# A change to a kernel

A Trainium2 kernel in Tile for eight cores. Each change is traced through the code before it is run; then its result is given, and at the end why.

## The inputs

From the reference program:

~~~python
kernel_name = 'mk_cond_resid_d1_seqx_r4_1c5ae6'
~~~

The reference program's inputs, by name, type and shape, before any split over the cores:

~~~text
x: bfloat16 [128, 64, 256]
cond_1024: bfloat16 [128, 256]
L0_cond_w_q: bfloat16 [256, 256]
L0_cond_b_q: bfloat16 [256]
L0_cond_w_k: bfloat16 [256, 256]
L0_cond_b_k: bfloat16 [256]
L0_cond_w_v: bfloat16 [256, 256]
L0_cond_b_v: bfloat16 [256]
L0_cond_w_o: bfloat16 [256, 256]
L0_cond_b_o: bfloat16 [256]
L0_cond_w_f1: bfloat16 [256, 1024]
L0_cond_b_f1: bfloat16 [1024]
L0_cond_w_f2: bfloat16 [1024, 256]
L0_cond_b_f2: bfloat16 [256]
L0_cond_w_ada: bfloat16 [256, 1536]
L0_cond_b_ada: bfloat16 [1536]
~~~

## The kernel

This version passes the check below. Parts that the changes do not touch are left out, as marked.

~~~python
import math
import numpy as np
import concourse.bass as bass
from concourse import mybir
from concourse.libnrt import PhysicalAddress, logical_to_physical_core_id
from concourse.masks import make_identity
from concourse.replica_groups import get_dma_mask_from_physical
AF = mybir.ActivationFunctionType
ALU = mybir.AluOpType
AX = mybir.AxisListType
BF = mybir.dt.bfloat16
F32 = mybir.dt.float32
D, H, HD, FF = 256, 16, 16, 1024
NT, NG, GT = 8, 4, 2
EPS = 1e-7
R = math.atanh(float(np.float32(1.0 - 1e-5)))
def _beta(a, b):
    return math.exp(math.lgamma(a) + math.lgamma(b) - math.lgamma(a + b))
BETA = _beta(HD / 2, 0.5) / _beta(D / 2, 0.5)
P0 = "D Ds E F Fs res"
P1 = "D Ds E F Fs res xs hs0 sqv"
P2 = "D Ds E res xs hs0 sqv"
P3 = "xs hs0 sqv"
BIAS = {}
def input_shard_spec():
    ax = ("core_a", "core_b", "hbm")
    return {"x": (ax, None, None), "cond_1024": (ax, None)}
class Lazy:
    def __init__(self, vb, shape_ap, chain):
        self.vb, self.shape_ap, self.chain = vb, shape_ap, chain
    def __getitem__(self, k):
        return Lazy(self.vb, self.shape_ap[k], self.chain + [("__getitem__", (k,), {})])
    def _via(self, m, a, k):
        return Lazy(self.vb, getattr(self.shape_ap, m)(*a, **k), self.chain + [(m, a, k)])
    def rearrange(self, *a, **k):
        return self._via("rearrange", a, k)
    def unsqueeze(self, *a):
        return self._via("unsqueeze", a, {})
    def to_broadcast(self, *a):
        return self._via("to_broadcast", a, {})
    def real(self):
        ap = self.vb.tile
        for m, a, k in self.chain:
            ap = getattr(ap, m)(*a, **k)
        return ap
class VBank:
    def __init__(self, kind, shape, dt, turn):
        self.kind, self.shape, self.dt, self.turn = kind, shape, dt, turn
        self.tile = None
class Op:
    __slots__ = ("eng", "m", "a", "k", "grp", "cost", "deps", "outs", "ndep", "ready", "tail", "vbs", "i", "fin", "hook", "cols", "weight", "key", "stage", "cfg", "tag", "alt")
SWITCH_NS = 109.0
FILL_COLS = 256
class Clock:
    TICK, ENTRY, SLOW, FAST, RATE, CAP = 3413.0, 3060.0, 0.84, 0.515, 1.25, 300.0
    def __init__(self):
        self.count, self.credit, self.at = {}, 0.0, 0.0
    def ns_per_column(self, t):
        return self.FAST if self.count.get(int((t - 1446.0) // self.TICK) - 1, 0.0) >= self.ENTRY else self.SLOW
    def done(self, t, cols):
        k = int((t - 1446.0) // self.TICK)
        self.count[k] = self.count.get(k, 0.0) + cols
        self.credit = min(self.credit - self.RATE * (t - self.at), self.CAP) + cols
        self.at = t
    def wanted(self, t0, t1):
        short = self.RATE * (t1 - self.at) - min(self.credit, self.CAP)
        room = (t1 - t0) * 0.9 / (self.ns_per_column(t0) * FILL_COLS)
        return max(0, int(min(short / FILL_COLS, room)))
class Order:
    LAT = {"PE": 200.0, "DVE": 135.0, "ACT": 150.0, "POOL": 90.0, "SP": 0.0}
    def __init__(self):
        self.ops, self.grp, self.log, self.when, self.stage = [], 0.0, {}, {}, "0"
        self.stream, self.turns, self.taken = "ada", {}, {}
    def turn(self, kind):
        k = (self.stream, kind)
        self.turns[k] = self.turns.get(k, -1) + 1
        return k, self.turns[k]
    @staticmethod
    def region(ap):
        if isinstance(ap, Lazy):
            return id(ap.vb), None
        t = ap.tensor
        key = t.name
        try:
            dims = [list(z) for z in ap.ap]
            p0, pn = ap.start_partition, ap.partition_size
            row = max(int(dims[0][0]), 1)
            f0 = int(ap.offset) % row
            f1 = f0 + sum(int(st) * (int(c) - 1) for st, c in dims[1:]) + 1
            return key, (p0, p0 + pn, f0, f1)
        except Exception:
            return key, (0, 128, 0, 1 << 30)
    def operands(self, m, a, k):
        def is_ap(v):
            return isinstance(v, Lazy) or (hasattr(v, "tensor") and hasattr(v, "ap"))
        outs, ins_ = [], []
        a = list(a)
        for n, v in k.items():
            if is_ap(v):
                (outs if n in ("out", "accum_out") else ins_).append(v)
        if "out" not in k:
            outs.append(a[0])
            a = a[1:]
        ins_ += [v for v in a if is_ap(v)]
        return outs, ins_
    @staticmethod
    def cost(eng, m, outs, ins_, k):
        def n(ap):
            ap = ap.shape_ap if isinstance(ap, Lazy) else ap
            r = 1
            for z in ap.shape[1:]:
                r *= int(z)
            return r
        def psum(ap):
            return isinstance(ap, Lazy)
        def bf(ap):
            return (ap.vb.dt if isinstance(ap, Lazy) else ap.dtype) == BF
        o = outs[-1] if outs else None
        full = max([n(z) for z in outs] + [n(z) for z in ins_])
        if eng == "PE":
            return max(14.0, n(outs[0]) * 0.52)
        if eng == "SP":
            return 50.0
        anyp = any(psum(z) for z in outs + ins_)
        allbf = all(bf(z) for z in outs + ins_ if n(z) > 1)
        if eng == "ACT":
            aps = sum(1 for z in (k.get("scale"), k.get("bias")) if z is not None and not isinstance(z, float))
            return 93 * aps + (max(95.0, 50 + 0.835 * full) if anyp else max(95.0, 90 + 0.85 * full)) + (93 if "accum_out" in k else 0)
        if eng == "POOL":
            return 60 + 0.9 * full if m == "memset" else 146 + (1.88 if m == "tensor_tensor" else 4.0) * full
        if m == "reciprocal":
            return 66 + 6.3 * full
        aps = sum(1 for z in ins_ if n(z) == 1)
        if m == "tensor_scalar" and allbf and not anyp and full > 8:
            return 65 + 65 * aps + 0.26 * full
        if m in ("tensor_tensor", "tensor_mul", "tensor_add", "tensor_sub") and allbf and not anyp:
            return 68 + 0.52 * full
        return 68 + 1.04 * full
    def add(self, eng, real, m, a, k, alt=None, tag=None):
        outs, ins_ = self.operands(m, a, k)
        op = Op()
        op.eng, op.m, op.a, op.k, op.grp, op.hook = eng, getattr(real, m), a, k, self.grp, None
        f = k.pop("cost_scale", 1.0) if "cost_scale" in k else 1.0
        op.cost = f * self.cost(eng, m, outs, ins_, k)
        if eng == "PE":
            full = outs[0].shape_ap if isinstance(outs[0], Lazy) else outs[0]
            op.cols = float(np.prod([int(z) for z in full.shape[1:]]))
            rows = ins_[0].shape_ap if isinstance(ins_[0], Lazy) else ins_[0]
            op.weight = op.cols * int(rows.shape[0]) / 128.0
            op.cols *= f
            up = lambda z: 32 if z <= 32 else 64 if z <= 64 else 128
# ... lines 152 to 157 left out
        op.deps, op.outs, op.i, op.stage = set(), [], len(self.ops), self.stage
# ... lines 159 to 184 left out
    def lat(self, d, o):
        if d.eng == o.eng:
            return 0.0 if d.eng in ("PE", "SP") else self.LAT[d.eng] - 5.0
        if d.eng == "SP":
            return 2200.0
        return self.LAT[d.eng]
    def plan(self, period, banks, bias):
        ops = self.ops
# ... lines 193 to 210 left out
        while todo:
            best = None
            lowest = min([slots[i] for i in range(banks) if not used[i]], default=None)
            for e, lst in ready.items():
# ... lines 215 to 217 left out
                for op in lst:
                    st = start[op.i]
                    if st < fe:
                        st = fe
                    if e == "PE" and op.cfg != cfg and st < fe + SWITCH_NS:
                        st = fe + SWITCH_NS
                    if st > lo + 40.0:
                        continue
                    ok = True
                    for vb in op.vbs:
                        if vb not in held:
                            if lowest is None or taken.get(vb.turn[0], 0) != vb.turn[1]:
                                ok = False
                                break
                            if lowest > st:
                                st = lowest
                    if ok and st <= lo + 40.0:
                        cand.append((st, op))
                        if st < lo:
                            lo = st
                if not cand or (best is not None and lo >= best[0]):
                    continue
                best = min(((c, o) for c, o in cand if c <= lo + 40.0), key=lambda z: (z[1].key, z[1].i))
            assert best is not None, "no instruction can be issued"
            st, op = best
            cost = op.cost
            if op.eng == "PE":
                t0 = max(free["PE"], 2500.0)
                count = clock.wanted(t0, st) if st > t0 else 0
                if count:
                    seq.append((None, banks, count))
                    ns = clock.ns_per_column(t0) * FILL_COLS
                    for j in range(count):
                        clock.done(t0 + ns * (j + 1), FILL_COLS)
                    st = max(st, t0 + ns * count + (SWITCH_NS if op.cfg != (128, 128) else 0.0))
                cfg = op.cfg
                cost = max(14.0 if op.cols != 1 else 26.0, op.cols * clock.ns_per_column(st))
                clock.done(st + cost, op.weight)
            new = []
            for vb in op.vbs:
                if vb not in held:
                    i = min((i for i in range(banks) if not used[i]), key=lambda i: slots[i])
                    used[i] = True
                    taken[vb.turn[0]] = vb.turn[1] + 1
                    held[vb] = i
                    new.append((vb, i))
            seq.append((op, new, st))
            fin = st + cost
            end = max(end, fin)
            free[op.eng] = fin
            ready[op.eng].remove(op)
            todo -= 1
            for vb in op.vbs:
                left[vb] -= 1
                freed[vb] = max(freed.get(vb, 0.0), fin + self.LAT[op.eng])
                if left[vb] == 0:
                    used[held[vb]] = False
                    slots[held[vb]] = freed[vb]
            for o in op.outs:
                start[o.i] = max(start[o.i], fin + self.lat(op, o))
                ndep[o.i] -= 1
                if ndep[o.i] == 0:
                    ready[o.eng].append(o)
        return end, seq
    def run(self, period, banks, make, fill, pooled=(), bias=lambda op: 0.0):
        for op in self.ops:
            if op.alt and (op.grp, op.tag) in pooled:
                op.eng, op.m, op.a, op.k, op.cost = op.alt
        for op in self.ops:
            for d in op.deps:
                if op.grp == 1 and d.grp == 0 and d.stage in "EF" and type(op.grp) is int: print("XDEP", op.stage, op.eng, op.m.__name__, d.stage, d.eng, d.m.__name__, [self.region(z) for z in self.operands(op.m.__name__, op.a, op.k)[0]], [self.region(z) for z in self.operands(d.m.__name__, d.a, d.k)[0]])
        for op in reversed(self.ops):
            op.tail = op.cost + max([self.lat(op, z) + z.tail for z in op.outs], default=0.0)
        end, seq = self.plan(period, banks, bias)
        for op, new, count in seq:
            if op is None:
                fill(new, count)
                continue
            for vb, i in new:
                vb.tile = make(vb, i)
            conv = lambda v: v.real() if isinstance(v, Lazy) else v
            op.m(*[conv(v) for v in op.a], **{n: conv(v) for n, v in op.k.items()})
            if op.hook:
                op.hook()
class Either:
    def __init__(self, order, dve, pool):
        self.order, self.dve, self.pool, self.tag = order, dve, pool, None
    def at(self, tag):
        self.tag = tag
        return self
    def __getattr__(self, m):
        tag = self.tag
        return lambda *a, **k: self.order.add("DVE", self.dve, m, a, k, ("POOL", getattr(self.pool, m), a, k), tag)
class Eng:
    def __init__(self, order, name, real):
        self.order, self.name, self.real_engine = order, name, real
    def __getattr__(self, m):
        return lambda *a, **k: self.order.add(self.name, self.real_engine, m, a, k)
def kernel(tc, ins, outs):
    nc = tc.nc
    od = Order()
    V, S, G, PE = Eng(od, "DVE", nc.vector), Eng(od, "ACT", nc.scalar), Eng(od, "POOL", nc.gpsimd), Eng(od, "PE", nc.tensor)
    SP = Eng(od, "SP", nc.sync)
    VG = Either(od, nc.vector, nc.gpsimd)
# ... lines 322 to 326 left out
    dr = tc.tile_pool(name="dr", bufs=1, space=bass.MemoryType.DRAM)
    with cst as C, psc as PS, dr as DR:
        def copy(tag, dst, src):
            od.add("ACT", nc.scalar, "copy", (dst, src), {}, ("DVE", nc.vector.tensor_copy, (dst, src), {}), tag)
        def mm(out_, lhsT, rhs, start, stop=True, f=1.0):
            PE.matmul(out_, lhsT, rhs, start=start, stop=stop, skip_group_check=True, cost_scale=f)
        recv = [C.tile([128, 7, GT, D], BF, name=f"recv{g}") for g in range(NG)]
        def vbank(kind, shape, dt):
            n = int(np.prod(shape[1:]))
            ax = " ".join("abcd"[: len(shape) - 1])
            like = recv[0][:].rearrange("p a b c -> p (a b c)")[0 : shape[0], 0:n].rearrange(f"p ({ax}) -> p {ax}", **dict(zip("abcd", shape[1:])))
            return Lazy(VBank(kind, shape, dt, od.turn(kind)), like, [])
        def bank(shape, dt=F32):
            return vbank("mm", shape, dt)
        LONG = ("hb0", "sbq", "sbk", "nx0", "nx1", "keo", "wv0", "xh2", "hb3", "wv1", "fv")
        class Work:
            def __init__(self, pre, ways):
                self.pre, self.ways, self.have = pre, ways, {}
            def tile(self, shape, dt, name, ways=None):
                n = f"{self.pre}{name}_{self.g % (NG if name in LONG else ways or self.ways)}"
                if n not in self.have:
                    self.have[n] = C.tile(shape, dt, name=n)
                return self.have[n]
        K, M = Work("k", 2), Work("m", 4)
        K.g = M.g = 0
        POOLED = set()
# ... lines 353 to 355 left out
        def load(tile, src, q=nc.sync, us=0.4, fixed=None):
            q.dma_start(out=tile, in_=src)
            arrive[0] += us * 1000.0
            od.when[tile.tensor.name] = fixed or arrive[0] + 1300.0
        fold = "(c p) f -> p c f"
        cond = C.tile([16, D], BF, name="cond")
        load(cond[:], ins["cond_1024"][:, :], nc.scalar, 0.0, 3600.0)
        xt = [C.tile([128, GT, D], BF, name=f"xt{g}") for g in range(NG)]
        xf = ins["x"][:, :, :].rearrange("(t b) s d -> (b s) t d", b=2)
        load(xt[0][:], xf[:, 0:GT])
        wada = [C.tile([128, 2, 512], BF, name=f"wada{j}") for j in range(3)]
        wsrc = w["w_ada"][:, :].rearrange(fold, p=128)
        load(wada[0][:], wsrc[:, :, 0:512], us=0.8)
        bada = C.tile([16, 6, D], BF, name="bada")
# ... lines 370 to 372 left out
        W = {}
        for n in "qk":
            W[n] = C.tile([128, 2, D], BF, name="w" + n)
            load(W[n][:], w["w_" + n][:, :].rearrange(fold, p=128))
        bqkvo = C.tile([128, 4, D], BF, name="bqkvo")
        nc.vector.memset(bqkvo[:], 0.0)
        Brow = {n: bqkvo[:, i] for i, n in enumerate("qkvo")}
        load(xt[1][:], xf[:, GT : 2 * GT])
        for n in "v":
            W[n] = C.tile([128, 2, D], BF, name="w" + n)
# ... lines 383 to 387 left out
        for n in "o":
            W[n] = C.tile([128, 2, D], BF, name="w" + n)
# ... lines 390 to 392 left out
        w1 = C.tile([128, 2, FF], BF, name="w1")
        load(w1[:], w["w_f1"][:, :].rearrange(fold, p=128), us=1.6)
        w2 = C.tile([128, 8, D], BF, name="w2")
        load(w2[:], w["w_f2"][:, :].rearrange(fold, p=128), us=1.6)
        b1r = C.tile([8, 128], BF, name="b1r")
        load(b1r[:], w["b_f1"][:].rearrange("(c p) -> c p", p=128), us=0.1)
        warm = C.tile([128, 256], BF, name="warm")
        nc.vector.memset(warm[:], 0.0)
        bias2 = C.tile([128, D], BF, name="bias2")
        nc.vector.memset(bias2[:], 0.0)
        load(bias2[1:2], w["b_f2"][:].unsqueeze(0), us=0.1)
        ident = C.tile([128, 128], BF, name="ident")
        make_identity(nc, ident[:])
        od.when[ident[:].tensor.name] = 2500.0
        sel = C.tile([128, 16, 64], BF, name="sel")
        S.copy(sel[:], ident[:, 0:16].unsqueeze(2).to_broadcast([128, 16, 64]))
        hind = C.tile([128, 8], BF, name="hind")
        hind32 = C.tile([128, 8], F32, name="hind32")
        V.tensor_reduce(hind32[:], ident[:].rearrange("p (a d) -> p a d", d=16), AX.X, ALU.add)
        V.tensor_copy(hind[:], hind32[:])
        mask = C.tile([128, 2], F32, name="mask")
        V.tensor_reduce(mask[:], hind32[:].rearrange("p (a b) -> p b a", b=2), AX.X, ALU.add)
        hflat = C.tile([128, 6 * 136], BF, name="hflat")
# ... lines 416 to 421 left out
        selv = C.tile([128, 2, 8], BF, name="selv")
        V.tensor_copy(selv[:], ident[:, 32:48].rearrange("p (a r) -> p r a", r=2))
        expE = C.tile([128, 4, 8, 16], BF, name="expE")
        S.copy(expE[:].rearrange("p i a d -> p (i a) d"), ident[:, 0:32].unsqueeze(2).to_broadcast([128, 32, 16]))
        facs = [C.tile([128, GT * 128], BF, name=f"fac{i}") for i in range(2)]
        for i in range(2):
            G.memset(facs[i][:], 0.0)
        pm4 = C.tile([128, 4], F32, name="pm4")
        V.tensor_reduce(pm4[:], ident[:].rearrange("p (g j) -> p j g", j=32)[:, 0:4], AX.X, ALU.add)
        selp = C.tile([128, 2, 2, 64], BF, name="selp")
        S.copy(selp[:].rearrange("p f r k -> p (f r) k"), pm4[:].unsqueeze(2).to_broadcast([128, 4, 64]))
        ones = C.tile([128, 128], BF, name="ones")
        G.memset(ones[:], 1.0)
        vaug = [C.tile([128, 4, 8, 17], BF, name=f"vaug{g}") for g in range(NG)]
        for g in range(NG):
            G.memset(vaug[g][:, :, :, 16:17], BETA)
        negm = [C.tile([128, GT, 4, 32], BF, name=f"negm{i}") for i in range(NG)]
        for i in range(NG):
            G.memset(negm[i][:], 0.0)
        ip = [C.tile([128, GT, 128], BF, name=f"ip{i}") for i in range(NG)]
# ... lines 442 to 446 left out
        condT = C.tile([128, 2, 16], BF, name="condT")
        V.tensor_copy(condT[:], ct_ps[:])
        ada = C.tile([128, 6, D], BF, name="ada")
# ... lines 450 to 458 left out
        adr = [DR.tile([16, 2, D], BF, name=f"adr{j}") for j in range(3)]
        tab = {}
        for n, j in (("sc1", 1), ("gm", 2), ("sc2", 4), ("gl", 5)):
            if j != 5:
                SP.dma_start(out=adr[j // 2][:], in_=ada[0:16, j // 2 * 2 : j // 2 * 2 + 2])
            tab[n] = C.tile([128, NT, D], BF, name="tab" + n)
# ... lines 465 to 467 left out
        od.stage = "R"
        bst = C.tile([128, NT, 6], F32, name="bst")
        mv = C.tile([128, NT, 2], F32, name="mv")
        uid = [0]
        def small(n, name, pool=None):
            uid[0] += 1
            return C.tile([128, n], F32, name=f"s_{name}_{uid[0]}")
# ... lines 475 to 497 left out
        qx, x2, Bx = (C.tile([128, NT], F32, name=z) for z in ("qx", "x2", "Bx"))
        mx = mv[:, :, 0]
        xh = [C.tile([128, GT, D], BF, name=f"xh{g}") for g in range(NG)]
# ... lines 501 to 517 left out
        od.grp = 0.7
        row_stats(1, NG)
        od.grp = 0
        od.stage = "W"
        od.stream, od.grp = "ffn", 1.0
        w1T = C.tile([128, 8, D], BF, name="w1T")
# ... lines 524 to 530 left out
        b1c = C.tile([128, 8], BF, name="b1c")
        V.tensor_copy(b1c[:], ps[:])
        gram = C.tile([128, 2, D], BF, name="gram")
        w12 = C.tile([128, 2, D], BF, name="w12")
        w1b = C.tile([128, 2], BF, name="w1b")
        for k in range(2):
            blk = slice(k * 128, k * 128 + 128)
            pg, pw = bank([128, D]), bank([128, D])
            for c in range(8):
                mm(pg[:, k * 128 :], w1T[:, c, blk], w1T[:, c, k * 128 :], start=c == 0, stop=c == 7)
            for c in range(8):
                mm(pw[:], w1T[:, c, blk], w2[:, c], start=c == 0, stop=c == 7)
            copy(f"gr{k}", gram[:, k, k * 128 :], pg[:, k * 128 :])
            if k == 0:
                pt = bank([128, 128], BF)
                PE.transpose(pt[:], gram[:, 0, 128:], ident[:])
                V.tensor_copy(gram[:, 1, 0:128], pt[:])
            copy(f"w12{k}", w12[:, k], pw[:])
            pb = bank([128, 1])
            for c in range(8):
                mm(pb[:], w1T[:, c, blk], b1c[:, c : c + 1], start=c == 0, stop=c == 7)
            V.tensor_copy(w1b[:, k : k + 1], pb[:])
        pb = bank([128, 2])
        for k in range(2):
            for c in range(8):
                mm(pb[:, k : k + 1], w2[:, c, k * 128 : k * 128 + 128], b1c[:, c : c + 1], start=k == 0 and c == 0, stop=c == 7)
        bcol = C.tile([128, 2], BF, name="bcol")
        V.tensor_copy(bcol[:], pb[:])
        pr = bank([1, D], BF)
        for k in range(2):
            PE.transpose(pr[:, k * 128 : k * 128 + 128], bcol[:, k : k + 1], ident[:])
        V.tensor_copy(bias2[0:1], pr[:])
        pb = bank([128, 1])
        for c in range(8):
            mm(pb[:], b1c[:, c : c + 1].to_broadcast([128, 128]), b1c[:, c : c + 1], start=c == 0, stop=c == 7)
        b1sq = C.tile([128, 1], F32, name="b1sq")
        V.tensor_copy(b1sq[:], pb[:])
        def modulated(g, xs, sh):
            ps = bank([128, 2, GT * 128])
            for ft in range(2):
                fs = slice(ft * 128, ft * 128 + 128)
                for t in range(GT):
                    mm(ps[:, ft, t * 128 : t * 128 + 128], xs[:, t, fs], ident[:], start=ft == 0 and t == 0, stop=False)
            for ft in range(2):
                fs = slice(ft * 128, ft * 128 + 128)
                mm(ps[:, ft], ada[:, sh, fs], sel[:, 4 * g : 4 * g + 4], start=False)
            hb = K.tile([128, 2, GT * 128], BF, name=f"hb{sh}")
            copy(f"hb{sh}", hb[:], ps[:])
            hs = K.tile([128, 2, GT * 128], BF, name=f"hs{sh}")
            VG.at(f"hs{sh}").tensor_tensor(hs[:], hb[:], hb[:], ALU.mult)
            return hb, hs
        def half_log(dst, src, scale):
            S.activation(dst, src, AF.Ln)
            S.activation(dst, dst, AF.Exp, scale=scale)
        def mobius(u, gate, base, nm):
            wv = K.tile([128, GT, D], BF, name=f"wv{nm}")
            pw = M.tile([128, 2, GT], F32, name=f"pw{nm}")
            sw, sx = small(GT, "sw"), small(GT, "sx")
            def junk(i):
                i += 6 * K.g
                return (w1[:].rearrange("p a (b d) -> p (a b) d", d=D), w2[:], w1T[:])[i // 8][:, i % 8]
            def square(tag, out_, a, scale, acc):
                od.add("ACT", nc.scalar, "activation", (out_, a, AF.Square), {"scale": scale, "accum_out": acc},
                       ("DVE", nc.vector.scalar_tensor_tensor, (out_, a, scale * scale, a, ALU.mult, ALU.mult), {"accum_out": acc}), tag)
            for t in range(GT):
                V.scalar_tensor_tensor(wv[:, t], u[t], 1.0, gate[:, t], ALU.mult, ALU.mult, accum_out=sw[:, t : t + 1])
            for t in reversed(range(GT)):
                square(f"{od.stage}u{t}", junk(t), u[t], 1.0 / R, pw[:, 0, t : t + 1])
            for t in range(GT):
                V.tensor_tensor_reduce(out=junk(2 + t), in0=base[:, t], in1=wv[:, t], scale=1.0, scalar=0.0, op0=ALU.mult, op1=ALU.add, accum_out=sx[:, t : t + 1])
                square(f"{od.stage}w{t}", junk(4 + t), wv[:, t], 1.0, pw[:, 1, t : t + 1])
            return wv, sw, sx, pw
        def affine(tag, out_, a, scale, bias):
            od.add("ACT", nc.scalar, "activation", (out_, a, AF.Identity), {"bias": bias, "scale": scale},
                   ("DVE", nc.vector.tensor_scalar, (out_, a, scale, bias, ALU.mult, ALU.add), {}), tag)
        SIDE = ("swD", "sxk", "kB", "S2", "sd2", "mean2", "xB", "nm1", "nl", "mq", "m2", "t3", "bp")
        def chain(name=""):
            return VG.at(od.stage + ("s" if name in SIDE else ""))
        def gt(a, b, op, name):
            o = small(GT, name)
            chain(name).tensor_tensor(o[:], a, b, op)
            return o[:]
        def gs(a, c0, c1, o0, o1, name):
            o = small(GT, name)
            chain(name).tensor_scalar(o[:], a, c0, c1, o0, o1)
            return o[:]
        MUL, ADD, SUB = ALU.mult, ALU.add, ALU.subtract
        def mobius_scalars(pw, floor, sx, xx2, xB):
            rat = small(2 * GT, "rat")[:].rearrange("p (a t) -> p a t", a=2)
            r0 = small(GT, "r0")[:]
            if floor is None:
                V.tensor_scalar(r0, pw[:, 0], 1.0, None, ALU.max)
            else:
                V.tensor_tensor(r0, pw[:, 0], floor, ALU.max)
            V.reciprocal(r0, r0)
            V.scalar_tensor_tensor(rat[:, 0], pw[:, 1], 1e-18, r0, ALU.max, ALU.mult)
            V.tensor_scalar(rat[:, 1], pw[:, 1], 1e-18, None, ALU.max)
            lw = small(2 * GT, "lw")[:].rearrange("p (a t) -> p a t", a=2)
            S.activation(lw, rat, AF.Ln)
            f = small(GT, "f")[:]
            S.activation(f, lw[:, 0], AF.Exp, scale=0.5)
            kpi = small(GT, "kpi")[:]
            S.activation(kpi, lw[:, 1], AF.Exp, scale=-0.5)
            S.activation(f, f, AF.Exp, scale=-2.0)
            ep = gs(f, 1.0, 1.0, MUL, ADD, "ep")
            em = gs(f, -1.0, 1.0, MUL, ADD, "em")
# ... lines 637 to 653 left out
        flr = [C.tile([128, 2, GT], F32, name=f"flr{i}") for i in range(NG)]
        of = out[:, :, :].rearrange("(r c t b) s d -> r c (b s) t d", r=8, c=NG, b=2)
        res = [None] * NG
        last = [[] for _ in range(NG)]
        def group(g):
            K.g = M.g = od.grp = od.stream = g
            ts_ = slice(2 * g, 2 * g + 2)
            od.stage = "A"
            xs = K.tile([128, GT, D], BF, name="xs")
            if g == 0:
# ... lines 664 to 668 left out
                VG.at("xs").tensor_tensor(xs[:], xh[g][:], tab["sc1"][:, ts_], ALU.mult)
# ... lines 670 to 673 left out
            icm = K.tile([128, GT * 128], F32, name="icm")
            V.tensor_scalar(icm[:], n1[:], 1.0 / (R * R), 1.0, ALU.mult, ALU.max)
            icl = K.tile([128, GT * 128], F32, name="icl")
            S.activation(icl[:], icm[:], AF.Ln)
            icr = K.tile([128, GT * 128], BF, name="icr")
# ... lines 679 to 683 left out
            for i, n in enumerate("qkv"):
# ... lines 685 to 691 left out
                sq = K.tile([128, 2, GT * 128], BF, name="sq" + n)
                sb = K.tile([128, 2, GT * 128], BF, name="sb" + n)
# ... lines 694 to 701 left out
            m1 = K.tile([48, GT * 128], F32, name="m1")
# ... lines 703 to 708 left out
            for i in (1, 0):
# ... lines 710 to 712 left out
                nx = K.tile([128, 2, GT * 128], BF, name=f"nx{i}")
# ... lines 714 to 716 left out
            keo = K.tile([128, 2, 4, 2, 64], BF, name="keo")
# ... lines 718 to 729 left out
            for pr in range(2):
                for b in range(4):
                    mm(fv_ps[64 * pr : 64 * pr + 64, b], fT[:, b * 64 : b * 64 + 64], selv[:, pr], start=b == 0)
            fv = M.tile([128, 4, 8], F32, name="fv")
            V.tensor_copy(fv[:], fv_ps[:])
# ... lines 735 to 738 left out
            )
            od.stage = "C"
            nm = negm[g]
            sc = [bank([128, 512]) for _ in range(4)]
            for ft in range(2):
                for b in range(4):
                    t, hf = divmod(b, 2)
                    for gp in range(4):
                        rg = slice(32 * gp, 32 * gp + 32)
                        co = (t * 2 + ft) * 128
                        mm(sc[gp][64 * hf : 64 * hf + 64, co : co + 128], qn[rg, ft, b * 64 : b * 64 + 64], keo[rg, ft, b], start=True, f=0.35)
            for gp in range(4):
                V.tensor_reduce(nm[:, :, gp, 0:4], sc[gp][:].rearrange("p (t j k) -> p t j k", t=GT, k=64), AX.X, ALU.max, negate=True)
            mT_ps = bank([128, GT * 128], BF)
            for t in range(GT):
                PE.transpose(mT_ps[:, t * 128 : t * 128 + 128], nm[:, t].rearrange("p g j -> p (g j)"), ident[:])
            mT = K.tile([128, GT * 128], BF, name="mT")
            copy("mT", mT[:], mT_ps[:])
            P = K.tile([128, 4, 512], BF, name="P", ways=2)
            sT = [bank([128, 512]) for _ in range(4)]
            for ft in range(2):
                for b in range(4):
                    for gp in range(4):
                        rg = slice(32 * gp, 32 * gp + 32)
                        co = (ft * 4 + b) * 64
                        mm(sT[gp][:, co : co + 64], keo[rg, ft, b], qn[rg, ft, b * 64 : b * 64 + 64], start=ft == 0 and b == 0, stop=False, f=0.35)
            for ft in range(2):
                for gp in range(4):
                    rg = slice(32 * gp, 32 * gp + 32)
                    mm(sT[gp][:, ft * 256 : ft * 256 + 256], selp[rg, ft], mT[rg], start=False, f=0.35)
            for gp in range(4):
                S.activation(P[:, gp], sT[gp][:], AF.Exp, scale=1.0 / math.sqrt(HD))
            on = K.tile([128, GT, 8, 2, 16], BF, name="on")
            obv = [bank([128, GT * 8, 17]) for _ in range(2)]
            for h in range(2):
                for b in range(4):
                    t, hf = divmod(b, 2)
                    for ft in range(2):
                        for gl in range(2):
                            gp = 2 * h + gl
                            co = (ft * 4 + b) * 64
                            for pr in range(2):
                                po = slice(64 * pr, 64 * pr + 64)
                                mm(obv[pr][64 * hf : 64 * hf + 64, t * 8 + ft * 4 + gp], P[po, gp, co : co + 64], vaug[g][po, b, ft * 4 + gp], start=True)
            rd = M.tile([128, 2, GT * 8], F32, name="rd")
            for pr in range(2):
                V.reciprocal(rd[:, pr], obv[pr][:, :, 16])
                V.tensor_mul(on[:, :, :, pr].rearrange("p t a d -> p (t a) d"), obv[pr][:, :, 0:16], rd[:, pr].unsqueeze(2).to_broadcast([128, GT * 8, 16]))
            oT_ps = bank([128, 2, GT * 128], BF)
            for ft in range(2):
                for t in range(GT):
                    PE.transpose(oT_ps[:, ft, t * 128 : t * 128 + 128], on[:, t, ft * 4 : ft * 4 + 4].rearrange("p a b d -> p (a b d)"), ident[:])
            oT = K.tile([128, 2, GT * 128], BF, name="oT")
            copy("oT", oT[:], oT_ps[:])
            ub = bank([128, GT, D])
            for t in range(GT):
                for c in range(2):
                    mm(ub[:, t], oT[:, c, t * 128 : t * 128 + 128], W["o"][:, c], start=t == 0 and c == 0, stop=False)
                mm(ub[:, t], ones[:], Brow["o"], start=False)
            u = [ub[:, t] for t in range(GT)]
            od.stage = "D"
            wv, sw, sx, pw = mobius(u, tab["gm"][:, ts_], xt[g][:], 0)
            swD = gs(sw[:], 1.0 / D, 0.0, MUL, ADD, "swD")
            nd, a1, bB = mobius_scalars(pw, None, sx[:], x2[:, ts_], Bx[:, ts_])
            l2 = small(2 * GT, "l2")[:].rearrange("p (a t) -> p a t", a=2)
            S.activation(l2, nd, AF.Ln)
            n2 = gt(l2[:, 0], l2[:, 1], SUB, "n2")
            S.activation(n2, n2, AF.Exp, scale=0.5)
            nc_ = gs(n2, EPS, 1.0 - 1e-5, ALU.max, ALU.min, "nc")
            nl = gs(n2, EPS, 2e-3, ALU.max, MUL, "nl")
            lp, lm = small(GT, "lp")[:], small(GT, "lm")[:]
            S.activation(lp, nc_, AF.Ln, bias=1.0)
            S.activation(lm, nc_, AF.Ln, bias=1.0, scale=-1.0)
            V.tensor_sub(lp, lp, lm)
            V.scalar_tensor_tensor(lp, nc_, 2.0, lp, ALU.mult, ALU.max)
# ... lines 814 to 828 left out
            rr, sd = small(GT, "rr")[:], small(GT, "sd")[:]
            S.activation(rr, q2, AF.Exp, scale=-0.5)
            S.activation(sd, q2, AF.Exp, scale=0.5)
            ca = gt(a1, rr, MUL, "ca")
            cm = gt(nm1, rr, MUL, "cm")
# ... lines 834 to 840 left out
            xh2 = K.tile([128, GT, D], BF, name="xh2")
            tmp = K.tile([128, GT, D], BF, name="tmp")
            for t in range(GT):
                tt = slice(t, t + 1)
                affine(f"Dt{t}", tmp[:, t], xt[g][:, t], ca[:, tt], cm[:, tt])
                V.scalar_tensor_tensor(xh2[:, t], wv[:, t], cb[:, tt], tmp[:, t], ALU.mult, ALU.add)
            od.stage = "E"
            xs2 = K.tile([128, GT, D], BF, name="xs2")
            VG.at("xs2").tensor_tensor(xs2[:], xh2[:], tab["sc2"][:, ts_], ALU.mult)
            hb, hs = modulated(g, xs2, 3)
            st3 = bank([128, 2, GT])
            for ft in range(2):
                for t in range(GT):
                    tk = slice(t * 128, t * 128 + 128)
                    mm(st3[:, 0, t : t + 1], hs[:, ft, tk], ones[:, 0:1], start=ft == 0 and t == 0)
                    mm(st3[:, 1, t : t + 1], hb[:, ft, tk], w1b[:, ft : ft + 1], start=False)
            pg = bank([128, 2, GT * 128])
            for ft in range(2):
                for c in range(2):
                    mm(pg[:, ft], gram[:, c, ft * 128 : ft * 128 + 128], hb[:, c], start=ft == 0 and c == 0)
            z = K.tile([128, 2, GT * 128], BF, name="z")
            V.tensor_mul(z[:], hb[:], pg[:])
            ii, fl = ip[g], flr[g]
            icg = M.tile([128, GT], F32, name="icg")
# ... lines 865 to 868 left out
            S.activation(ic2[:], icg[:], AF.Ln)
            S.activation(ii[:, :, 0], ic2[:], AF.Exp, scale=0.5)
            S.activation(ic2[:], ic2[:], AF.Exp, scale=0.5)
            s1 = gt(s1[:], ic2[:], MUL, "t1")
            t2 = gt(icg[:], b1sq[:, 0:1].to_broadcast([128, GT]), MUL, "t2")
            chain().tensor_tensor(t2, t2, s1, ADD)
            stz = bank([128, GT])
            for ft in range(2):
                for t in range(GT):
                    mm(stz[:, t : t + 1], z[:, ft, t * 128 : t * 128 + 128], ones[:, 0:1], start=ft == 0 and t == 0)
            V.tensor_tensor(t2, t2, stz[:], ADD)
            V.scalar_tensor_tensor(fl[:, 0], t2, 1.0 / (R * R), icg[:], ALU.mult, ALU.max)
            ig = small(GT, "ig")
            S.activation(ig[:], fl[:, 0], AF.Ln)
            S.activation(ii[:, :, 1], ig[:], AF.Exp, scale=0.5)
            iT_ps = bank([128, GT, 128], BF)
            for t in range(GT):
                PE.transpose(iT_ps[:, t], ii[:, t], ident[:])
            iT = K.tile([128, GT, 128], BF, name="iT")
            copy("iT", iT[:], iT_ps[:])
            ub = bank([128, GT, D])
            for t in range(GT):
                for c in range(2):
                    mm(ub[:, t], hb[:, c, t * 128 : t * 128 + 128], w12[:, c], start=t == 0 and c == 0, stop=False)
            for t in range(GT):
                mm(ub[:, t], iT[:, t], bias2[:], start=False)
            u = [ub[:, t] for t in range(GT)]
            od.stage = "F"
            wv, sw, sx, pw = mobius(u, tab["gl"][:, ts_], xh2, 1)
            sxt = gt(sx[:], sd2, MUL, "sxt")
            t3 = gt(sw[:], mean2, MUL, "t3")
            chain().tensor_tensor(sxt, sxt, t3, ADD)
            nd, a1, bB = mobius_scalars(pw, fl[:, 0], sxt, S2, xB)
            ra = small(GT, "ra")[:]
            V.reciprocal(ra, nd[:, 1])
            bp = gt(bB, ra, MUL, "bp")
            ea = gt(a1, sd2, MUL, "ea")
            em = gt(a1, mean2, MUL, "em")
            chain().tensor_tensor(ea, ea, ra, MUL)
            chain().tensor_tensor(em, em, ra, MUL)
            y = C.tile([128, GT, D], BF, name=f"y{g}")
            tmp = K.tile([128, GT, D], BF, name="tmpf")
            for t in range(GT):
                tt = slice(t, t + 1)
                affine(f"Ft{t}", tmp[:, t], xh2[:, t], ea[:, tt], em[:, tt])
                VG.at("res").tensor_tensor(tmp[:, t], tmp[:, t], xt[g][:, t], ALU.add)
                last[g].append(V.scalar_tensor_tensor(y[:, t], wv[:, t], bp[:, tt], tmp[:, t], ALU.mult, ALU.add))
            res[g] = y
        for g in range(NG):
            group(g)
        def make(vb, i):
            return PS.tile(vb.shape, vb.dt, name=f"{vb.kind}{i}", tag=f"{vb.kind}{i}")
        spare = PS.tile([128, 256], F32, name="spare")
        def fill(i, count):
            for _ in range(count):
                nc.tensor.matmul(spare[:], warm[:, 0:128], warm[:], start=True, stop=True, skip_group_check=True)
        with tc.collective(replica_groups=[list(range(8))], shared_outs=[z[:] for z in recv], sems=NG - 1 + GT) as cc:
            def gather(c, n0, n1, sem):
                tl = slice(n0, n1)
                for arm in tc.SwitchCoreId([mybir.EngineType.Pool, mybir.EngineType.SP]):
                    r = arm.logical % 8
                    root = logical_to_physical_core_id(arm.logical - r, arm.node_id_4)
                    if r == 0:
                        if sem == 0:
                            cc.wait_entry_barrier(synchronizes=[z[:] for z in recv])
                        n = 0
                        for k in range(1, 8):
                            ph = logical_to_physical_core_id(arm.logical + k, arm.node_id_4)
                            n += get_dma_mask_from_physical(ph, root).bit_count()
                        cc.wait_inc(cc.sems[sem], n, acquire=[recv[c][:, :, tl]])
                        nc.sync.dma_start(out=of[0, c][:, tl], in_=res[c][:, tl])
                        for t in range(n0, n1):
                            nc.sync.dma_start(out=of[1:8, c][:, :, t].rearrange("r p d -> p r d"), in_=recv[c][:, :, t])
                    else:
                        pa = PhysicalAddress.from_phys(root)
                        mask_ = get_dma_mask_from_physical(int(arm) % 128, root)
                        cc.remote_dma(recv[c][:, r - 1, tl], res[c][:, tl], remote_sem=cc.sems[sem],
                                      pid=pa.pnc, routing_id=pa.rid, dma_engine_mask=mask_)
            for g in range(NG):
                if g < NG - 1:
                    last[g][-1].hook = lambda g=g: gather(g, 0, GT, g)
                else:
                    for t in range(GT):
                        last[g][t].hook = lambda t=t: gather(NG - 1, t, t + 1, NG - 1 + t)
            ET = mybir.EngineType
            with tc.manual_schedule(engines={ET.PE, ET.Activation, ET.DVE, ET.Pool}):
                od.run(7000.0, 7, make, fill, POOLED, lambda op: BIAS.get((op.grp, op.stage), 0.0))
~~~

## The check

Each version is built for the chip and then run in the instruction-level simulator with its race detector on. The run must end, and the outputs must be finite and agree with the reference within bounds. A version can fail by a data race, a semaphore race, a deadlock, NaN or inf, wrong values, a read of memory that it has not written, or a refusal by the build. The simulator fills memory that was never written with NaN and refuses most reads of bytes that still belong to an earlier tile. Tile gives a tile its slot at its first write; tiles of one tag take their slots in the order in which the code first writes them, while other ready work may be reordered; a deadlock over slots is found when the kernel is built.

## Change 1, to the kernel above

~~~diff
--- before.py
+++ after.py
@@ -17,11 +17,11 @@
 def _beta(a, b):
     return math.exp(math.lgamma(a) + math.lgamma(b) - math.lgamma(a + b))
 BETA = _beta(HD / 2, 0.5) / _beta(D / 2, 0.5)
-P0 = "D Ds E F Fs res"
-P1 = "D Ds E F Fs res xs hs0 sqv"
-P2 = "D Ds E res xs hs0 sqv"
-P3 = "xs hs0 sqv"
-BIAS = {}
+P0 = "hs0 sqq sbk mT D xs2 hb3 E Fw0 Fs res"
+P1 = "w1T3 w1T7 xs hb0 sqq sbk sqk sbv Ds D Dt1 xs2 E Fw1 Ft0 Ft1"
+P2 = "xs hs0 sqq sbk sqv Dw0 Dw1 Ds D Dt0 Dt1 xs2 iT Fw0 Fw1 F Fs res"
+P3 = "xs hb0 sbq sqq oT Dw0 Ds D hs3 E Fw1 Fs Ft0"
+BIAS = {(0, "0"): 10360, (0, "R"): -9711, (1, "R"): 391, (2, "R"): 19395, (3, "R"): -1465, (1, "W"): -13921, (0, "A"): -5723, (0, "C"): -3819, (0, "D"): 7332, (0, "E"): 13500, (0, "F"): 34355, (1, "A"): 1068, (1, "B"): -12322, (1, "C"): 2737, (1, "D"): 1531, (1, "E"): 5703, (1, "F"): 37992, (2, "A"): 7797, (2, "B"): 3665, (2, "C"): 766, (2, "D"): -572, (2, "E"): -4725, (2, "F"): 30567, (3, "A"): 17982, (3, "B"): -1571, (3, "C"): -1063, (3, "D"): 21020, (3, "E"): -7768, (3, "F"): -622, }
 def input_shard_spec():
     ax = ("core_a", "core_b", "hbm")
     return {"x": (ax, None, None), "cond_1024": (ax, None)}
@@ -83,7 +83,7 @@
         key = t.name
         try:
             dims = [list(z) for z in ap.ap]
-            p0, pn = ap.start_partition, ap.partition_size
+            p0, pn = ap.start_partition(), ap.partition_size()
             row = max(int(dims[0][0]), 1)
             f0 = int(ap.offset) % row
             f1 = f0 + sum(int(st) * (int(c) - 1) for st, c in dims[1:]) + 1
@@ -283,9 +283,6 @@
         for op in self.ops:
             if op.alt and (op.grp, op.tag) in pooled:
                 op.eng, op.m, op.a, op.k, op.cost = op.alt
-        for op in self.ops:
-            for d in op.deps:
-                if op.grp == 1 and d.grp == 0 and d.stage in "EF" and type(op.grp) is int: print("XDEP", op.stage, op.eng, op.m.__name__, d.stage, d.eng, d.m.__name__, [self.region(z) for z in self.operands(op.m.__name__, op.a, op.k)[0]], [self.region(z) for z in self.operands(d.m.__name__, d.a, d.k)[0]])
         for op in reversed(self.ops):
             op.tail = op.cost + max([self.lat(op, z) + z.tail for z in op.outs], default=0.0)
         end, seq = self.plan(period, banks, bias)
@@ -595,7 +592,7 @@
             for t in range(GT):
                 V.scalar_tensor_tensor(wv[:, t], u[t], 1.0, gate[:, t], ALU.mult, ALU.mult, accum_out=sw[:, t : t + 1])
             for t in reversed(range(GT)):
-                square(f"{od.stage}u{t}", junk(t), u[t], 1.0 / R, pw[:, 0, t : t + 1])
+                S.activation(junk(t), u[t], AF.Square, scale=1.0 / R, accum_out=pw[:, 0, t : t + 1])
             for t in range(GT):
                 V.tensor_tensor_reduce(out=junk(2 + t), in0=base[:, t], in1=wv[:, t], scale=1.0, scalar=0.0, op0=ALU.mult, op1=ALU.add, accum_out=sx[:, t : t + 1])
                 square(f"{od.stage}w{t}", junk(4 + t), wv[:, t], 1.0, pw[:, 1, t : t + 1])
@@ -790,12 +787,12 @@
                     PE.transpose(oT_ps[:, ft, t * 128 : t * 128 + 128], on[:, t, ft * 4 : ft * 4 + 4].rearrange("p a b d -> p (a b d)"), ident[:])
             oT = K.tile([128, 2, GT * 128], BF, name="oT")
             copy("oT", oT[:], oT_ps[:])
-            ub = bank([128, GT, D])
+            ub = [bank([128, D]) for _ in range(GT)]
             for t in range(GT):
                 for c in range(2):
-                    mm(ub[:, t], oT[:, c, t * 128 : t * 128 + 128], W["o"][:, c], start=t == 0 and c == 0, stop=False)
-                mm(ub[:, t], ones[:], Brow["o"], start=False)
-            u = [ub[:, t] for t in range(GT)]
+                    mm(ub[t][:], oT[:, c, t * 128 : t * 128 + 128], W["o"][:, c], start=c == 0, stop=False)
+                mm(ub[t][:], ones[:], Brow["o"], start=False)
+            u = [ub[t][:] for t in range(GT)]
             od.stage = "D"
             wv, sw, sx, pw = mobius(u, tab["gm"][:, ts_], xt[g][:], 0)
             swD = gs(sw[:], 1.0 / D, 0.0, MUL, ADD, "swD")
@@ -886,13 +883,13 @@
                 PE.transpose(iT_ps[:, t], ii[:, t], ident[:])
             iT = K.tile([128, GT, 128], BF, name="iT")
             copy("iT", iT[:], iT_ps[:])
-            ub = bank([128, GT, D])
+            ub = [bank([128, D]) for _ in range(GT)]
             for t in range(GT):
                 for c in range(2):
-                    mm(ub[:, t], hb[:, c, t * 128 : t * 128 + 128], w12[:, c], start=t == 0 and c == 0, stop=False)
+                    mm(ub[t][:], hb[:, c, t * 128 : t * 128 + 128], w12[:, c], start=c == 0, stop=False)
             for t in range(GT):
-                mm(ub[:, t], iT[:, t], bias2[:], start=False)
-            u = [ub[:, t] for t in range(GT)]
+                mm(ub[t][:], iT[:, t], bias2[:], start=False)
+            u = [ub[t][:] for t in range(GT)]
             od.stage = "F"
             wv, sw, sx, pw = mobius(u, tab["gl"][:, ts_], xh2, 1)
             sxt = gt(sx[:], sd2, MUL, "sxt")
@@ -925,11 +922,13 @@
         with tc.collective(replica_groups=[list(range(8))], shared_outs=[z[:] for z in recv], sems=NG - 1 + GT) as cc:
             def gather(c, n0, n1, sem):
                 tl = slice(n0, n1)
+                first = not started
+                started.append(c)
                 for arm in tc.SwitchCoreId([mybir.EngineType.Pool, mybir.EngineType.SP]):
                     r = arm.logical % 8
                     root = logical_to_physical_core_id(arm.logical - r, arm.node_id_4)
                     if r == 0:
-                        if sem == 0:
+                        if first:
                             cc.wait_entry_barrier(synchronizes=[z[:] for z in recv])
                         n = 0
                         for k in range(1, 8):
@@ -944,12 +943,16 @@
                         mask_ = get_dma_mask_from_physical(int(arm) % 128, root)
                         cc.remote_dma(recv[c][:, r - 1, tl], res[c][:, tl], remote_sem=cc.sems[sem],
                                       pid=pa.pnc, routing_id=pa.rid, dma_engine_mask=mask_)
+            sent, started = [], []
+            def finished(g, t):
+                sent.append((g, t))
+                if g == NG - 1:
+                    gather(g, t, t + 1, NG - 1 + t)
+                elif len([z for z in sent if z[0] == g]) == GT:
+                    gather(g, 0, GT, g)
             for g in range(NG):
-                if g < NG - 1:
-                    last[g][-1].hook = lambda g=g: gather(g, 0, GT, g)
-                else:
-                    for t in range(GT):
-                        last[g][t].hook = lambda t=t: gather(NG - 1, t, t + 1, NG - 1 + t)
+                for t in range(GT):
+                    last[g][t].hook = lambda g=g, t=t: finished(g, t)
             ET = mybir.EngineType
             with tc.manual_schedule(engines={ET.PE, ET.Activation, ET.DVE, ET.Pool}):
-                od.run(7000.0, 7, make, fill, POOLED, lambda op: BIAS.get((op.grp, op.stage), 0.0))
+                od.run(7380.0, 7, make, fill, POOLED, lambda op: BIAS.get((op.grp, op.stage), 0.0))
~~~

### Trace

1. The hunks in order:
 - P0 to P3 and BIAS: engine choices per tag and planner biases.
 - `region`: `start_partition` and `partition_size` become calls, so the planner's overlap boxes change.
 - `run`: a print loop goes.
 - `mobius`: the square of `u` becomes a fixed ScalarE activation.
 - Stages D and F: `ub`, one [128, 2, 256] fp32 bank, becomes two [128, 256] banks with tags `mm{i}`.
 - `gather`: the barrier goes to the first gather emitted, through `started`. Hooks are set on every `last[g][t]`, with `sent` counting them.
 - `od.run`: 7000.0 becomes 7380.0.

2. Engine choices. Is any alternative illegal for its operands? `copy` tags (`hb0`, `hb3`, `mT`, `oT`, `iT`) swap ScalarE for VectorE `tensor_copy`, with one PSUM input. `VG` tags go to GpSimd, which the Trainium skill's PSUM page bars from PSUM. `hs0` and `hs3` read `hb[:]` and write `hs[:]`, both SBUF. `xs` and `xs2` read `xh`/`xh2` and `tab`; `res` reads `tmp` and `xt`. The `D`, `E` and `F` scalars use `small` tiles, and the printed one that needs PSUM is written `V.tensor_tensor(t2, t2, stz[:], ADD)`, outside the choice. `Dw0`, `Dw1`, `Fw0` and `Fw1` become `scalar_tensor_tensor` with `wv` twice, in SBUF. `Dt` and `Ft` become `tensor_scalar` with two fp32 [128,1] pointers. The lines for `sqq`, `sbk`, `sbq`, `sqk`, `sbv`, `sqv`, `w1T3` and `w1T7` are left out, so they are not judged. Each visible choice is legal.

3. The square of `u`. Its old VectorE alternative passed `a` twice, and for `u` that meant two PSUM tensor inputs, the second of which the Trainium skill's PSUM page says reads as zeros. The new line is `S.activation(junk(t), u[t], AF.Square, scale=1.0 / R, accum_out=...)`: ScalarE, one PSUM input, SBUF outputs, the same arithmetic as the old default. No tag `Du` or `Fu` remains in the lists, so nothing refers to the lost choice.

4. `region`. Before, if these names are methods, `p0 + pn` raised and the `except` gave the whole tile. Now boxes are exact in partitions and a hull in elements. Can a true overlap be missed? Take `nm[:, :, gp, 0:4]` in [128, 2, 4, 32]: row 256, gp = 0 gives f0 = 0, f1 = 128 + 3 + 1 = 132; gp = 3 gives 96 to 228. The reader `nm[:, t]` is 0 to 128 or 128 to 256, and meets every writer's hull. `ii[:, :, 0]` spans 0 to 129, and `ii[:, :, 1]` spans 1 to 130; both reads `ii[:, t]`, 0 to 128 and 128 to 256, meet them. `qn[rg, ft, ...]` keeps partitions 32gp to 32gp+32. Broadcasts have step 0 and add nothing to the hull, which matches the bytes read. A hull can only add dependencies.

5. `junk` scratches over weights. Index i + 6g: group 0 uses `w1` pieces 0 to 5; group 1 uses 6, 7 of `w1` and 0 to 3 of `w2`; group 2 uses 4 to 7 of `w2` and 0, 1 of `w1T`; group 3 uses 2 to 7 of `w1T`, ending at 23, so 23 // 8 = 2 is in range. Could a junk write now be emitted before the weight's last read? The stage W reads `w1T[:, c, blk]` lie at 256c and up, and junk piece c covers 256c to 256c+256, so the boxes meet. The W operations are recorded before `group(g)` is called. How `add` keeps its log for partly overlapping boxes is left out. Across groups the pieces are disjoint, so the orderings dropped there protected no common byte. These junk values are never read afterwards.

6. Could the planner's missed edge become a hardware race? The planner only fixes the emission order; Tile makes the semaphores from the emitted accesses. A missed edge would thus give a wrong program order, and step 4 found none among the printed accesses. The DRAM tiles `adr` are also passed through `region`; a call that raises falls to the whole-tile box, and the lines that read them back are left out.

7. `ub` in D. For each t: c = 0 has `start=c == 0`, true; c = 1 adds; the `ones` and `Brow` product adds with start False. Each t owns a bank, so t = 1's start clears bits only in its own bank, by the zero-region rule on the Trainium skill's PSUM page. Stage F does both t for c = 0, 1 and then adds `iT[:, t]`; again each bank has one start first. A `Lazy` box is None, so accesses of one bank meet whole, and its writes keep their order. `u[t]` is [128, 256], the shape used by `gate[:, t]`.

8. Bank count. Seven `mm` tags plus `spare` make 8 banks of 2 KiB. A [128, 256] fp32 tile is 1 KiB, within one bank. The peak in one group is four `sc` or `sT` banks, and `ub` needs two. Could partial holds by several streams stop the planner? Holding 3 + 3 + 1 while each needs one more is conceivable; `assert best is not None` would then stop the build. Which holds occur depends on the `plan` lines left out, on BIAS and on 7380.0. Each stream takes banks in its `turn` order, and a held bank is only handed on when `left[vb] == 0`, with the emission following that order, so slots reused under one tag do not cross. This remains open as a possibility, not a finding.

9. Gathers. `sent` and `started` are bound before `od.run`, where the hooks fire. Exact boxes let `y[:, 1]` be emitted before `y[:, 0]`. For g < 3 the second arrival gives a count of 2 = GT and calls `gather(g, 0, 2, g)` once, after both writes. For g = 3, t picks semaphore 3 or 4; 3 + 2 = 5 are allocated. Each semaphore is waited on once, with n summed over the 7 senders' masks, and senders use the same `sem` number for the same slice.

10. Barrier. If group 1 finishes before group 0, the old test `sem == 0` would put the barrier behind another wait. Now the first emitted gather has `started` empty, so `first` is true exactly once; it is computed before `SwitchCoreId`, so all arms agree. Every core emits the same gather sequence, so root waits and sends follow one order and no cycle appears. The y tiles are one per group, so a send's source is not overwritten.

11. Weighing. Nothing printed gives a certain fault. The riskiest new access is the reordered use allowed by exact boxes, chiefly the send of `res[c]`, which the test `len([z for z in sent if z[0] == g]) == GT` closes. The remaining doubts include the unseen log handling in `add` and a bank hold in `plan`, which could show as wrong values, a read of memory not written or a failed build. A pass is forecast.

Verdict before the run: it passes the check (chance of passing: 80 in 100).

### Result

The version passed the check.

## Why change 1 passed

A near version read memory that it had not written, or went out of bounds:

~~~text
concourse.bass_interp.WorkerFailure: Worker process crashed during simulation: 6 (exit code 1)
Worker 6 raised RuntimeError: Attempt to read data for sbuf tensor y1_440 (id: 312) accessed memory that's partially uninitialized
~~~

From that version to this one:

~~~diff
--- before.py
+++ after.py
@@ -923,9 +923,11 @@
             def gather(c, n0, n1, sem):
                 tl = slice(n0, n1)
+                first = not started
+                started.append(c)
                 for arm in tc.SwitchCoreId([mybir.EngineType.Pool, mybir.EngineType.SP]):
                     r = arm.logical % 8
                     root = logical_to_physical_core_id(arm.logical - r, arm.node_id_4)
                     if r == 0:
-                        if sem == 0:
+                        if first:
                             cc.wait_entry_barrier(synchronizes=[z[:] for z in recv])
                         n = 0
@@ -942,10 +944,14 @@
                         cc.remote_dma(recv[c][:, r - 1, tl], res[c][:, tl], remote_sem=cc.sems[sem],
                                       pid=pa.pnc, routing_id=pa.rid, dma_engine_mask=mask_)
+            sent, started = [], []
+            def finished(g, t):
+                sent.append((g, t))
+                if g == NG - 1:
+                    gather(g, t, t + 1, NG - 1 + t)
+                elif len([z for z in sent if z[0] == g]) == GT:
+                    gather(g, 0, GT, g)
             for g in range(NG):
-                if g < NG - 1:
-                    last[g][-1].hook = lambda g=g: gather(g, 0, GT, g)
-                else:
-                    for t in range(GT):
-                        last[g][t].hook = lambda t=t: gather(NG - 1, t, t + 1, NG - 1 + t)
+                for t in range(GT):
+                    last[g][t].hook = lambda g=g, t=t: finished(g, t)
             ET = mybir.EngineType
             with tc.manual_schedule(engines={ET.PE, ET.Activation, ET.DVE, ET.Pool}):
~~~

The easiest place to break is the send of `y`. Called as methods, `start_partition()` and `partition_size()` give `region` exact boxes: with row 512, `y[:, 0]` covers 0 to 256 and `y[:, 1]` covers 256 to 512. They do not meet, so the planner may emit `y[:, 1]` first. `gather(g, 0, GT, g)` reads the whole of `res[c][:, 0:2]`, so it must be emitted after both writes.

`elif len([z for z in sent if z[0] == g]) == GT:` ensures that: only the second arrival of a group sends. The near version hung the send on `last[g][-1].hook`, that is, on the write of t = 1 alone. Its message, "sbuf tensor y1_440 ... partially uninitialized", names group 1's `y`. The likely reader is the `cc.remote_dma` source on worker 6, emitted while `y[:, 0]` was unwritten. For g = 3 each t sends its own slice, so order does not matter there.

In the starting kernel `last[g][-1].hook` was safe, likely because the uncalled methods sent `region` to its whole-tile box and kept the two writes in order; the dependency lines of `add` are left out. The rule, as the message shows for `y1`: the simulator refuses most reads of SBUF bytes not yet written.

On a chip. No chip run of this version is shown, and a pass in the simulator leaves that open.

The trace in hindsight. Step 9 decided it: "Exact boxes let `y[:, 1]` be emitted before `y[:, 0]`", closed by the count of 2. Five steps contain errors.

Steps 1 and 7 place the `ub` products in stages D and F: they are recorded while `od.stage` is still "C" and "E", and only their readers follow the change to "D" and "F". What step 7 says of the start flags holds.

Step 2, "scalars use `small` tiles": `icg` is an `M.tile` and `b1sq` a `C.tile`, both in SBUF.

Step 8, "The peak in one group is four": `mT_ps` can be held until its copy while all four `sT` banks are taken, so at least five.

Step 10, its "root waits": `cc.wait_inc`, as called here, only declares a count and holds no engine; later accesses of the acquired `recv` slice wait. The pass bears out its "no cycle appears".

The pass settles the bank hold of step 8 for this schedule, and, in the simulator, the log doubt of steps 5 and 11 and the `adr` doubt of step 6. Steps 2, 5, 6 and 8 leaned on left-out lines.

To carry over. When a change narrows the overlap boxes that order a planner's emission, check each hook that stood on the last of several slice writes and then reads the whole tile: it must fire only after all the writes, here by counting them.
